# A change to a kernel

A Trainium2 kernel in raw Bass. Each change is traced through the code before it is run; then its result is given, and at the end why.

## The inputs

From the reference program:

~~~python
kernel_name = 'mk_flamingo_gated_d1_seqx_r4_5d6da5'
~~~

The reference program's inputs, by name, type and shape:

~~~text
x: float32 [4, 1024, 256]
ctx_1024: float32 [4, 154, 256]
g_xattn: float32 [1]
g_ffn: float32 [1]
L0_xattn_Wk: float32 [256, 256]
L0_xattn_Wv: float32 [256, 256]
L0_xattn_Wq: float32 [256, 256]
L0_xattn_Wo: float32 [256, 256]
L0_xattn_p_params: float32 [16, 9]
L0_ffn_gate_w: float32 [8, 256]
L0_ffn_correction_bias: float32 [8]
L0_ffn_Wg: float32 [8, 256, 128]
L0_ffn_Wu: float32 [8, 256, 128]
L0_ffn_Wd: float32 [8, 128, 256]
L0_ffn_Wg_s: float32 [256, 128]
L0_ffn_Wu_s: float32 [256, 128]
L0_ffn_Wd_s: float32 [128, 256]
~~~

## The kernel

This version passes the check below. Parts that the changes do not touch are left out, as marked.

~~~python
from contextlib import ExitStack
import concourse.bass as bass
import numpy as np
from concourse import mybir
F32 = mybir.dt.float32
F32R = mybir.dt.float32r
ALU = mybir.AluOpType
ACT = mybir.ActivationFunctionType
AX_X = mybir.AxisListType.X
# ... lines 10 to 19 stand in the diff
HALF = 512
NSTK = H // 2
PAIR = 2 * KL
SW = PAIR + 2 * DIST
# ... lines 24 to 26 left out
NEG = -1e30
# ... lines 28 to 64 left out
def attention(nc, outer, ctx, x1, tg, t):
    def sb(name, shape, dt=F32, where=ctx):
        return where.enter_context(nc.sbuf_tensor(name, shape, dt))
    def sem(name):
        return outer.enter_context(nc.semaphore(name))
    TU = NT // 2
    gates = sb("gates", [P, 2], where=outer)
    wo = sb("wo", [P, 2, D], where=outer)
    va = sb("va", [P, H, 32], where=outer)
    vb = sb("vb", [P, NG, 4, 32], where=outer)
    ex = sb("ex", [P, 2, 5, HALF], where=outer)
# ... lines 76 to 84 left out
    def con(name, p0=0, p1=P):
        lo, hi = CONST[name]
        return cst[p0:p1, lo:hi]
# ... lines 88 to 91 left out
    idr, cmask = sb("idr", [P, P], F32R), sb("cmask", [P, P], F32R)
    ctxb = sb("ctxb", [P, C, KPAD])
    stats, mv = sb("stats", [P, TU, 6]), sb("mv", [P, TU, 2])
    veps, rstd = sb("veps", [P, TU]), sb("rstd", [P, TU])
    km = sb("km", [96, NSTK, SW], F32R)
    ks = sb("ks", [P, NSTK, PAIR], F32R)
# ... lines 98 to 108 stand in the diff
    raws = (raw_first, raw)
    wq = raw[:, 0, :].rearrange("p (c d) -> p c d", c=C)
    den_d = nc.dram_tensor("den_d", (4, NG * HALF), F32).ap()
    rden_d = nc.dram_tensor("rden_d", (4, NG * HALF), F32).ap()
    W = [ctx.enter_context(nc.psum_tensor(f"work{i}", [P, HALF], F32)) for i in range(2)]
    SM = ctx.enter_context(nc.psum_tensor("smax", [P, 3, HALF], F32))
    STP = ctx.enter_context(nc.psum_tensor("sT", [P, 2, HALF], F32))
    ST = [STP[:, i, :] for i in range(2)]
    MAX_BANKS = [SM[:, i, :] for i in range(3)]
    M_START = MAX_BANKS + ST
    OT = ctx.enter_context(nc.psum_tensor("oT", [P, HALF], F32))
    x_in, w_in, c_in = [sem(f"x_in{i}") for i in range(B)], sem("w_in"), sem("ctx_in")
    wk_in, kv_in, x_first = sem("wk_in"), sem("wv_wo_in"), sem("x_first_half_in")
    const_set, pool_set, wq_set, rel_set = sem("const_set"), sem("pool_set"), sem("wq_set"), sem("rel_set")
    rel_step = sem("rel_step")
    waited = sem("waited")
    g_set = sem("g_set")
    stat_s, mv_s, veps_s, rstd_s, xn_s = sem("stat"), sem("mv"), sem("veps"), sem("rstd"), sem("xn")
    xT_ps, xT_hi, work_free = sem("xT_ps"), sem("xT_hi"), sem("work_free")
    k_ps, kp_s, kh_s, kl_s, v_ps = sem("k_ps"), sem("kp"), sem("k_hi"), sem("k_lo"), sem("v_ps")
    kh_first = sem("k_hi_first_batch")
# ... lines 130 to 138 stand in the diff
    at_s, y_ps = sem("at"), sem("y_ps")
    NI = 20
    NW0, NWORK = 13, 18
    FIRST_USE, K_USE, X_USE, V_USE, Q_USE, M_USE, Y_USE = (0, 11), 0, (3, 11), 5, (6, 13), (8, 15), (9, 16)
# ... lines 143 to 171 stand in the diff
    def batches(eng, unit):
# ... lines 173 to 184 left out
    def sync(sp, load_weights):
        for dst, src in ((cst[:], t["cst"][:, 0:NKEPT]), (raw[:, 1, 0:2 * P], t["cst"][:, NKEPT:NKEPT + 2 * P])):
            sp.dma_start(dst, src).then_inc(w_in, 16)
        sp.dma_start(x1[:, 0:TU, :], t["x"][0][:, 0:TU, :]).then_inc(x_first, 16)
        for dst, src in ((raw[:, 0, :], t["wq"].rearrange("p c d -> p (c d)")), (rel[:], t["rel"]), (gates[:], t["gates"])):
# ... lines 190 to 198 left out
        def q_stack(h, part):
            n = slice(h * HALF, (h + 1) * HALF)
            for r, src in enumerate((qh, ql, qh)):
                for i in (2 * part, 2 * part + 1):
                    sp.dma_start(qs[32 * r:32 * r + 32, i::4, n].bitcast(F32),
                                 src[32 * i:32 * i + 32, :, :].bitcast(F32)).then_inc(qs_in[h][part], 16)
# ... lines 205 to 215 stand in the diff
            sp.dma_start(den_d.rearrange("j (g n) -> j g n", g=NG), kept[HD::32, :, :]).then_inc(den_out, 16)
# ... lines 217 to 228 left out
        def unit(b, h, carry, ahead):
# ... lines 230 to 241 left out
            if h == 1 and ahead:
                sp.wait_ge(kl_s, 2 * (b + 2))
                sp.nop().then_inc(waited, 1)
# ... lines 245 to 254 stand in the diff
                sp.wait_ge(st_ps, NI * u + 15)
# ... lines 256 to 264 left out
        for part in range(2):
            q_stack(0, part)
        sp.wait_ge(v_ps, 1)
        sp.wait_ge(kl_s, 2)
# ... lines 269 to 275 stand in the diff
        batches(sp, unit)
        divisors(2 * B - 1, 1)
# ... lines 278 to 285 stand in the diff
            nc.gpsimd.tensor_tensor(veps[:], mv[:, :, 1], con("eps"), ALU.add).then_inc(veps_s, 1)
            pool.wait_ge(veps_s, u + 1)
            nc.gpsimd.tensor_tensor(rstd[:], veps[:], con("mhalf"), ALU.pow).then_inc(rstd_s, 1)
        def divide(u, h):
            pool.wait_ge(rden_in, 128 * (u + 1))
            pool.wait_ge(shift_in, 64 * (u + 1))
            pool.nop().then_inc(waited, 1)
            for g in range(2):
                nc.gpsimd.tensor_tensor(at[:, g, :], raws[h][:, g, :], at[:, g, :], ALU.mult).then_inc(at_s, 1)
        def short_chunk(b):
# ... lines 296 to 302 stand in the diff
            pool.wait_ge(work_free, use + 1)
            pool.nop().then_inc(waited, 1)
            nc.gpsimd.tensor_copy(va[:, :, 0:HD], vs[:, 0:D].rearrange("p (h d) -> p h d", h=H)).then_inc(v_s, 1)
            strip = con("strip").unsqueeze(1).unsqueeze(3).broadcast_to([P, NG, 4, HD])
# ... lines 307 to 350 stand in the diff
                rstd_of(u + 2)
# ... lines 352 to 361 stand in the diff
        rstd_of(1)
        short_chunk(0)
        values(7)
        near(0, True)
        batches(pool, unit)
        return lambda: divide(2 * B - 1, 1)
    def scalar(act):
# ... lines 369 to 372 left out
        def constants_late():
            nc.scalar.copy(cmask[:], raw[:, 1, P:2 * P]).then_inc(const_set, 1)
            act.wait_ge(rel_set, 3)
            for r, src in enumerate((relh, relh, rell)):
                nc.scalar.copy(km[32 * r:32 * r + 32, :, PAIR:SW],
# ... lines 378 to 384 stand in the diff
                               con("head", 96, 128).rearrange("p (s j) -> p s j", j=2)[:, par::2, :].unsqueeze(3)
                               .broadcast_to([32, NG, 2, K1])).then_inc(const_set, 1)
            nc.scalar.copy(ks[96:128, :, :].rearrange("p s (j k) -> p s j k", j=2),
                           con("head", 96, 128).rearrange("p (s j) -> p s j", j=2).unsqueeze(3)
                           .broadcast_to([32, NSTK, 2, KL])).then_inc(const_set, 1)
        def x_hi(u, use, chunks=range(C)):
            for c in chunks:
                act.wait_ge(xT_ps, 2 * u + c + 1)
                nc.scalar.copy(xth[:, c, :], W[(use + c) % 2][:]).then_inc(xT_hi, 1)
# ... lines 394 to 405 stand in the diff
            for j in range(2):
                nc.scalar.mul(km[:, stk, j * KL:(j + 1) * KL], kp[:, stk, :], con("odd", 0, 96)[:, j:j + 1])\
                    .then_inc(kh_first, 1)
        def q_out(u, use, chunks=range(C)):
# ... lines 410 to 421 stand in the diff
                act.wait_ge(at_s, 2 * (u - 1))
            nc.scalar.copy(raws[h][:, g, :], OT[:]).then_inc(raw_s, 1)
        def unit(b, h, carry, ahead):
# ... lines 425 to 435 stand in the diff
                    x_hi(u + 2, NW0 + X_USE[h], (i - 6,))
                if i == 11 and ahead:
                    for part in range(2):
# ... lines 439 to 450 stand in the diff
                    k_hi(b + 1, (i - 14,))
# ... lines 452 to 454 left out
        constants_late()
# ... lines 456 to 471 stand in the diff
        last_one.then_inc(pool_set, 1)
        def tile_stats(b, h, tiles=range(TU)):
            for i in tiles:
                nc.vector.bn_stats(stats[:, i, :], x1[:, b * NT + TU * h + i, :]).then_inc(stat_s, 1)
# ... lines 476 to 489 left out
        def x_lo(u, use, chunks=range(C)):
# ... lines 491 to 494 left out
        def q_lo(u, use, chunks=range(C)):
            for c in chunks:
                dve.wait_ge(q_hi, 2 * u + c + 1)
                nc.vector.tensor_tensor(ql[:, c, :], W[(use + c) % 2][:], qh[:, c, :], ALU.subtract)\
                    .then_inc(work_free, 1)
# ... lines 500 to 512 left out
        def k_lo_first(part):
            stk = slice(K_PARTS[part].start, K_PARTS[part].stop)
# ... lines 515 to 517 left out
                done = nc.vector.scalar_tensor_tensor(lo, kp[64:96, stk, :], con("odd", 64, 96)[:, j:j + 1], lo,
                                                      ALU.mult, ALU.subtract)
                if part == 2:
                    done.then_inc(kl_s, 1)
        def k_lo(b, heads):
            for j in heads:
                lo = km[64:96, :, j * KL:(j + 1) * KL]
                dve.wait_ge(kh_s, 2 * (b - 1) + j + 1)
                nc.vector.scalar_tensor_tensor(lo, kp[64:96, :, :], con("odd", 64, 96)[:, j:j + 1], lo,
                                               ALU.mult, ALU.subtract).then_inc(kl_s, 1)
# ... lines 528 to 575 stand in the diff
                .then_inc(nmh_s, 1)
            dve.wait_ge(nmh_s, 2 * b + h + 1)
            nc.vector.scalar_tensor_tensor(nm[:, r, H:2 * H], mx[:, r, :], -1.0, nm[:, r, 0:H],
# ... lines 579 to 589 stand in the diff
            dve.wait_ge(den_in, 16 * (u + 1))
            nc.vector.reciprocal(dent[:], dent[:]).then_inc(rden_s, 1)
        def residual(b, h, pr, use):
            dve.wait_ge(y_ps, 2 * (2 * b + h) + pr + 1)
            tile = b * NT + TU * h + 2 * pr
            xs = x1[:, bass.ds(tile, 2), :]
            nc.vector.scalar_tensor_tensor(xs, W[use % 2][:].rearrange("p (t d) -> p t d", t=2), tg[:, 0:1], xs,
                                           ALU.mult, ALU.add).then_inc(work_free, 1)
        def unused(n, b, use):
            dve.wait_ge(work_free, NW0 + NWORK * b + use)
            dve.sem_inc(work_free, n)
# ... lines 601 to 610 stand in the diff
                if i == 2 and ahead:
                    norm_stats(b + 1, h)
                if i in K_READ and ahead and h == 0:
                    part = K_READ.index(i)
                    k_in(b + 1, NW0 + K_USE + part, part)
                if i == 4 and ahead:
# ... lines 617 to 644 stand in the diff
                    if carry:
# ... lines 646 to 657 left out
        for j in range(2):
            nc.vector.tensor_scalar(relm[:, j, :], reld[:], con("odd")[:, j:j + 1], None, ALU.mult)
            last_one = nc.vector.tensor_scalar(relh[:, j, :], reld[:], con("odd")[:, j:j + 1], None, ALU.mult)
# ... lines 661 to 674 left out
        v_in(0, 7, True)
# ... lines 676 to 693 stand in the diff
        batches(dve, unit)
        def last_residual():
            for pr in range(2):
                residual(B - 1, 1, pr, NW0 + pr)
        return lambda: reciprocals(2 * B - 1), last_residual
    def tensor(pe):
        pe.wait_ge(w_in, 5 * 16)
        pe.wait_ge(wq_set, 2)
        ident = idr[:].bitcast(F32)
# ... lines 703 to 706 left out
        START = NWORK - NW0
        def transposes(u, b, use, chunks=range(C)):
            for c in chunks:
# ... lines 710 to 713 left out
                for j in range(TU):
                    last_one = nc.tensor.transpose(w[:, j * P:(j + 1) * P], xn[:, j, c * P:(c + 1) * P], ident)
                last_one.then_inc(xT_ps, 1)
        def keys(b, use_b, use, stacks=range(NSTK)):
            for s in stacks:
# ... lines 719 to 722 left out
                for c in range(C):
                    last_one = nc.tensor.matmul(W[(NW0 + use + part) % 2][0:96, k * KL:(k + 1) * KL], wk[:, c, s, :],
# ... lines 725 to 727 left out
        def values_in(b, use_b, use, parts=range(5)):
            for part in parts:
# ... lines 730 to 732 left out
                w = W[(NW0 + use) % 2]
                j = part - 1
                for c in range(C):
# ... lines 736 to 742 stand in the diff
                    last_one.then_inc(v_ps, 1)
        def queries(use_b, x_use, use, pieces=range(4)):
            for m, c in (divmod(piece, C) for piece in pieces):
                if c == 0:
                    pe.wait_ge(work_free, NW0 + NWORK * use_b + x_use + 2)
                    pe.wait_ge(work_free, NW0 + NWORK * use_b + use + m - 1)
                w = W[(NW0 + use + m) % 2]
                for k, (wa, xa) in enumerate(((wql, xth), (wqh, xtl), (wqh, xth))):
                    last_one = nc.tensor.matmul(w[:], wa[:, c, m * P:(m + 1) * P], xa[:, c, :],
                                                start=(c == 0 and k == 0), stop=(c == C - 1 and k == 2))
# ... lines 753 to 784 stand in the diff
            u = 2 * b + h
            g, i = divmod(step, 5)
            if not (start and step < 2):
                pe.wait_ge(exp_s, NI * u + step - 1)
# ... lines 789 to 820 stand in the diff
            pe.wait_ge(exp_s, NI * u + 5 * g + 4 + short)
            if not short:
                if not (start and g == 0):
                    pe.wait_ge(raw_s, NG * u + g)
# ... lines 825 to 834 stand in the diff
        def project(b, h, pr, use_b, use):
            pe.wait_ge(at_s, 2 * (2 * b + h + 1))
            w = work(use_b, use)
            for k in range(2):
                j = 2 * pr + k
                for g in range(2):
                    last_one = nc.tensor.matmul(w[:, k * D:(k + 1) * D], at[:, g, j * P:(j + 1) * P], wo[:, g, :],
                                                start=(g == 0), stop=(g == 1))
            last_one.then_inc(y_ps, 1)
        def unit(b, h, carry, ahead):
            u = 2 * b + h
            start = h == 0 and not carry
            for i in range(NI):
# ... lines 848 to 860 left out
                if i in (8, 9) and ahead and h == 0:
# ... lines 862 to 871 stand in the diff
        pe.wait_ge(wk_in, 16)
        keys(0, -1, START + 4)
# ... lines 874 to 895 stand in the diff
            values(B - 1, 1, NG - 1, short)
        def finish():
            for pr in range(2):
# ... lines 899 to 901 left out
def experts(nc, ctx, x1, tg, t, out, attend):
    (attend_sync, attend_gpsimd, attend_scalar, attend_vector, attend_tensor, scores_done, exp_done, raw_done,
     residual_done) = attend
    def sb(name, shape, dt=F32):
        return ctx.enter_context(nc.sbuf_tensor(name, shape, dt))
    def sem(name):
        return ctx.enter_context(nc.semaphore(name))
# ... lines 909 to 911 left out
    XW = 2 * C * I + D
    wx = sb("wx", [P, NE1, XW])
    cst = sb("cst2", [P, NCONST])
    def con(name, p0=0, p1=P):
        lo, hi = CONST[name]
        return cst[p0:p1, lo:hi]
# ... lines 918 to 926 left out
    rows = sb("rows", [32 + E, HALF])
# ... lines 928 to 940 left out
    R = 3
    sg = sb("sg", [P, R, HALF])
    hh, hl = sb("hh", [P, R, HALF], F32R), sb("hl", [P, R, HALF], F32R)
    def bank(name):
        return ctx.enter_context(nc.psum_tensor(name, [P, HALF], F32))
    PY = [bank("py0"), bank("py1")]
    PG = [bank("pg0"), bank("pg1")]
    PM = bank("pm")
# ... lines 949 to 958 left out
    waited = sem("waited_b")
# ... lines 960 to 1219 left out
        ident = con("ident")
# ... lines 1221 to 1352 left out
~~~

## The check

Each version is built for the chip and then run in the instruction-level simulator with its race detector on. The run must end, and the outputs must be finite and agree with the reference within bounds. A version can fail by a data race, a semaphore race, a deadlock, NaN or inf, wrong values, a read of memory that it has not written, or a refusal by the build. The simulator fills memory that was never written with NaN and refuses most reads of bytes that still belong to an earlier tile. The race detector takes semaphore waits and drains, with what follows from them, as order. Queue order serves between TensorE's matmuls and transposes, except in the row-tile case below; on another engine it does not order a compute instruction's write after an earlier compute instruction's read, whatever the distance. It also counts as data races, when nothing orders them, two engines on one PSUM bank and 32-partition quadrant, reads included; two matmuls from different row tiles of one tiling mode into one bank and quadrant; and two Pool instructions in which different Q7 cores both read or both write the same 16 partitions, the cores being counted from each operand's start partition. A wait on an engine's compute instruction covers its earlier compute instructions. Most reads of SBUF or PSUM bytes last written under another tensor's name are refused, padding included.

## Change 1, to the kernel above

~~~diff
--- before.py
+++ after.py
@@ -10,10 +10,12 @@
 P = 128
 B, S, D = 4, 1024, 256
 KL = 154
-K1 = KL - P
 KPAD = 160
 H, HD = 16, 16
 DIST = 4
+KM = P - DIST
+K1 = KL - KM
+ND = 7
 E, I = 8, 128
 NT = S // P
 C = D // P
@@ -98,11 +100,13 @@
     k2 = sb("k2", [P, NSTK, P], F32R)
     qs = sb("qs", [P, NSTK, S], F32R)
     vs = sb("vs", [P, D + 64])
-    sx = sb("sx", [P, 2, NSTK, SW])
-    relc, rotc, relr = sb("relc", [P, H, DIST]), sb("rotc", [P, H, 4, DIST]), sb("relr", [P, H, 4])
-    d0, d1 = sb("d0", [P, H, P]), sb("d1", [P, H, 32])
-    kp = d0[0:96, :, :].rearrange("p h k -> p (h k)")[:, 0:NSTK * KL].rearrange("p (s k) -> p s k", s=NSTK)
-    tp = sb("tp", [P, H, 32])
+    kp = sb("kp", [96, NSTK, KL])
+    relc, rotc = sb("relc", [P, 2 * H, DIST]), sb("rotc", [P, 2 * H, 4, DIST])
+    relr = sb("relr", [P, 2 * H, 4])
+    relr_h, relr_l = sb("relr_h", [P, 2 * H, 4], F32R), sb("relr_l", [P, 2 * H, 4], F32R)
+    d0 = [sb(f"d0{part}", [P, H, P], F32R) for part in ("h", "l")]
+    d0s = [sb(f"d0s{part}", [P, H, 32], F32R) for part in ("h", "l")]
+    d1 = [sb(f"d1{part}", [P, H, 32], F32R) for part in ("h", "l")]
     mx, nm = sb("mx", [P, NT, H]), sb("nm", [P, NT, 2 * H])
     mt = sb("mt", [2 * H, HALF], F32R)
     raw_first = sb("raw_first", [P, NG, HALF])
@@ -130,9 +134,8 @@
     q_ps, q_hi = sem("q_ps"), sem("q_hi")
     ks_in, k2_s, v_s = [sem(f"ks_in{g}") for g in range(NG)], sem("k2"), sem("v")
     qs_in, ms_in = [[sem(f"qs_in{h}{part}") for part in range(2)] for h in range(2)], sem("ms_in")
-    sm_ps, sx_s, mx_s = sem("scores_ps"), sem("sx"), sem("mx")
-    relc_s, d_s, sadd_s, sub_s = sem("relc"), sem("d"), sem("sadd"), sem("sub")
-    sub0_s = sem("sub0")
+    sm_ps, mx_s = sem("scores_ps"), sem("mx")
+    relc_s, d_s = sem("relc"), sem("d")
     nmh_s, nm_s, mT_ps, mT_s = sem("nm_hi"), sem("nm"), sem("mT_ps"), sem("mT")
     st_ps, exp_s, pv_ps, raw_s = sem("sT_ps"), sem("exp"), sem("pv_ps"), sem("raw")
     shift_in, den_out, den_in, rden_s, rden_out, rden_in = sem("shift_in"), sem("den_out"), sem("den_in"), sem("rden"), sem("rden_out"), sem("rden_in")
@@ -143,29 +146,28 @@
     K_PARTS = (range(0, 3), range(3, 6), range(6, 8))
     K_READ = (3, 4, 5)
     NM = TU * NSTK // 2
-    NEAR = NM
-    ORDER = ((0, 0), (0, 1), (2, 0), (2, 1), (1, 0), (1, 1), (0, 2), (0, 3),
-             (1, 2), (1, 3), (2, 2), (2, 3), (3, 0), (3, 1), (3, 2), (3, 3))
-    SECOND = 6
-    SEEK = ((2, 1, 2, 1, 2, 2, 1, 1, 1, 2, 1), (1, 1, 1, 1, 1, 2, 1, 1, 1, 2, 2, 1, 1))
+    PASS = (((2, 0), (2, 1), (3, 0), None, (3, 1), (2, 2), (2, 3), (3, 2), (3, 3),
+             (1, 0), (1, 1), (1, 2), (1, 3), (0, 0), (0, 1), (0, 2), (0, 3)),
+            ((0, 0), (0, 1), (1, 0), (1, 1), (2, 0), (2, 1), (0, 2), (0, 3),
+             (1, 2), (1, 3), (2, 2), (2, 3), (3, 0), (3, 1), (3, 2), (3, 3)))
+    REL = PASS[0].index(None)
+    SECOND = (REL, 6)
+    SEEK = ((1, 1, 1, 1, 2, 2, 1, 0, 1, 1, 1, 1, 0, 1, 1, 2), (1, 1, 1, 1, 1, 2, 1, 1, 1, 2, 2, 1, 1))
+    M_STEP = (15, 17)
     RING = 3
-    PER_MAX = 3 * NM
-    TILE0, TILE1 = (7, 8, 9, 9), (11, 12, 13)
+    PER_MAX, PER_PASS = 4 * NM, 4 * NM + 2
     def sought(h, step):
         return range(sum(SEEK[h][:step]), sum(SEEK[h][:step + 1]))
     def m_tile(h, p):
-        return TU * h + ORDER[p][0]
-    def m_stacks(p):
-        s = 2 * (0, 2, 1, 3)[ORDER[p][1]]
-        return slice(s, s + 2)
-    def is_near(h, q):
-        return h == 0 and ORDER[q // 2][0] < 2
-    def copied(q):
-        return sum(is_near(0, i) for i in range(q))
+        return TU * h + PASS[h][p][0]
+    def m_stack_of(h, q):
+        return 2 * (0, 2, 1, 3)[PASS[h][q // 2][1]] + q % 2
+    def is_rel(h, q):
+        return PASS[h][q // 2] is None
     def reduced(h, q):
-        return sum(not is_near(h, i) for i in range(q))
-    def near_copied(tile):
-        return copied(2 * max(p for p in range(NM) if ORDER[p][0] == tile) + 2)
+        return sum(not is_rel(h, i) for i in range(q))
+    def first_of(tile):
+        return min(p for p in range(len(PASS[0])) if PASS[0][p] is not None and PASS[0][p][0] == tile)
     def body(unit, b, first=False, last=False):
         unit(b, 0, not first, not last)
         unit(b, 1, True, not last)
@@ -205,11 +207,6 @@
         def k_stack(g):
             sp.dma_start(ks[0:96, 2 * g:2 * g + 2, :].bitcast(F32), km[:, 2 * g:2 * g + 2, 0:PAIR].bitcast(F32))\
                 .then_inc(ks_in[g], 16)
-        def m_stack(b, h):
-            q0 = HALF // 2 if h == 0 else 0
-            sp.wait_ge(mT_s, 2 * b + h + 1)
-            sp.dma_start(qs[96:128, :, h * HALF + q0:(h + 1) * HALF].bitcast(F32),
-                         mt[:, q0:HALF].unsqueeze(1).broadcast_to([32, NSTK, HALF - q0]).bitcast(F32)).then_inc(ms_in, 16)
         def divisors(u, h):
             kept = raws[h]
             sp.wait_ge(raw_s, NG * (u + 1))
@@ -245,10 +242,6 @@
                 for g in range(2):
                     sp.wait_ge(st_ps, NI * u + 5 * (g + 1))
                     k_stack(g)
-            if h == 0:
-                m_stack(b, 1)
-            elif ahead:
-                m_stack(b + 1, 0)
             if ahead:
                 sp.wait_ge(work_free, NW0 + NWORK * b + Q_USE[h] + 2)
                 sp.nop().then_inc(waited, 1)
@@ -269,7 +262,6 @@
         for g in range(NG):
             k_stack(g)
         sp.dma_start(ctxb[:], t["ctx"][1]).then_inc(c_in, 16)
-        m_stack(0, 0)
         sp.wait_ge(work_free, 12)
         for part in range(2):
             q_stack(1, part)
@@ -278,8 +270,9 @@
     def gpsimd(pool):
         nc.gpsimd.memset(va[:], 0.0).then_inc(pool_set, 1)
         nc.gpsimd.memset(vb[:], 0.0).then_inc(pool_set, 1)
-        nc.gpsimd.memset(tp[:], 0.0).then_inc(pool_set, 1)
         nc.gpsimd.memset(k2[:].bitcast(F32), 0.0).then_inc(pool_set, 1)
+        for part, rest in zip(d0s, (NEG, 0.0)):
+            nc.gpsimd.memset(part[:].bitcast(F32), rest).then_inc(pool_set, 1)
         pool.wait_ge(w_in, 5 * 16)
         def rstd_of(u):
             pool.wait_ge(mv_s, TU * (u + 1))
@@ -296,7 +289,7 @@
             pool.wait_ge(kl_s, 2 * (b + 1))
             pool.nop().then_inc(waited, 1)
             for par in range(2):
-                src = km[:, par::2, 0:PAIR].rearrange("p s (j k) -> p s j k", j=2)[:, :, :, P:KL]
+                src = km[:, par::2, 0:PAIR].rearrange("p s (j k) -> p s j k", j=2)[:, :, :, KM:KL]
                 dst = k2[0:96, par::2, :].rearrange("p s (q k) -> p s q k", q=4)[:, :, 2 * par:2 * par + 2, 0:K1]
                 nc.gpsimd.tensor_copy(dst, src).then_inc(k2_s, 1)
         def values(use):
@@ -307,44 +300,45 @@
             nc.gpsimd.tensor_tensor(vb[:, :, :, 0:HD], strip,
                                     vs[:, D:D + 64].rearrange("p (g d) -> p g d", g=NG).unsqueeze(2)
                                     .broadcast_to([P, NG, 4, HD]), ALU.mult).then_inc(v_s, 1)
-        def near(b, start, between=None):
-            for i, (dt, band, width) in enumerate(((d0, "band0", P), (d1, "band1", 32))):
-                n = 6 * b + 3 * i
-                pool.wait_ge(sx_s, NEAR * b + near_copied(i))
-                if i == 0 and not start:
-                    pool.wait_ge(sadd_s, 7 * b)
-                if not (i == 0 and start):
-                    pool.wait_ge(d_s, 4 * b + 2 * i)
-                pool.nop().then_inc(waited, 1)
-                src = sx[:, i, :, PAIR:SW].rearrange("p s (j d) -> p s j d", j=2)
-                nc.gpsimd.tensor_copy(relc[:].rearrange("p (s j) d -> p s j d", j=2), src).then_inc(relc_s, 1)
-                pool.wait_ge(relc_s, 2 * b + i + 1)
-                rot = con("rot").rearrange("p (r d) -> p r d", r=4).unsqueeze(1).broadcast_to([P, H, 4, DIST])
-                nc.gpsimd.tensor_tensor(rotc[:], relc[:].unsqueeze(2).broadcast_to([P, H, 4, DIST]), rot,
-                                        ALU.mult).then_inc(rel_step, 1)
-                pool.wait_ge(rel_step, n + 1)
-                nc.gpsimd.tensor_tensor(rotc[:, :, :, 0:2], rotc[:, :, :, 0:2], rotc[:, :, :, 2:4],
-                                        ALU.add).then_inc(rel_step, 1)
-                pool.wait_ge(rel_step, n + 2)
-                nc.gpsimd.tensor_tensor(relr[:], rotc[:, :, :, 0], rotc[:, :, :, 1], ALU.add).then_inc(rel_step, 1)
-                pool.wait_ge(rel_step, n + 3)
-                for half in (slice(0, H // 2), slice(H // 2, H)) if i == 0 else (slice(0, H),):
-                    heads = half.stop - half.start
-                    nc.gpsimd.tensor_tensor(
-                        dt[:, half, :].rearrange("p h (a r) -> p h a r", r=4),
-                        relr[:, half, :].unsqueeze(2).broadcast_to([P, heads, width // 4, 4]),
-                        con(band).rearrange("p (a r) -> p a r", r=4).unsqueeze(1)
-                        .broadcast_to([P, heads, width // 4, 4]), ALU.mult).then_inc(d_s, 1)
-            pool.wait_ge(d_s, 4 * b + 3)
-            nc.gpsimd.tensor_tensor(d1[:], d1[:], con("causal1").unsqueeze(1).broadcast_to([P, H, 32]),
+        def near(b, start):
+            n = 5 * b
+            pool.wait_ge(relc_s, 2 * (b + 1))
+            if not start:
+                pool.wait_ge(st_ps, NI * (2 * b - 1))
+            pool.nop().then_inc(waited, 1)
+            shape = [P, 2 * H, 4, DIST]
+            rot = con("rot").rearrange("p (r d) -> p r d", r=4).unsqueeze(1).broadcast_to(shape)
+            nc.gpsimd.tensor_tensor(rotc[:], relc[:].unsqueeze(2).broadcast_to(shape), rot, ALU.mult).then_inc(rel_step, 1)
+            pool.wait_ge(rel_step, n + 1)
+            nc.gpsimd.tensor_tensor(rotc[:, :, :, 0:2], rotc[:, :, :, 0:2], rotc[:, :, :, 2:4], ALU.add).then_inc(rel_step, 1)
+            pool.wait_ge(rel_step, n + 2)
+            nc.gpsimd.tensor_tensor(relr[:], rotc[:, :, :, 0], rotc[:, :, :, 1], ALU.add).then_inc(rel_step, 1)
+            pool.wait_ge(rel_step, n + 3)
+            pool.nop().then_inc(waited, 1)
+            nc.gpsimd.tensor_copy(relr_h[:], relr[:]).then_inc(rel_step, 1)
+            pool.wait_ge(rel_step, n + 4)
+            nc.gpsimd.tensor_tensor(relr_l[:], relr[:], relr_h[:], ALU.subtract).then_inc(rel_step, 1)
+            pool.wait_ge(rel_step, n + 5)
+            def banded(out, part, tile, band, width):
+                nc.gpsimd.tensor_tensor(
+                    out.rearrange("p h (a r) -> p h a r", r=4),
+                    part[:, tile * H:(tile + 1) * H, :].unsqueeze(2).broadcast_to([P, H, width // 4, 4]),
+                    con(band).rearrange("p (a r) -> p a r", r=4).unsqueeze(1).broadcast_to([P, H, width // 4, 4]),
+                    ALU.mult).then_inc(d_s, 1)
+            banded(d1[0][:], relr_h, 1, "band1", 32)
+            pool.wait_ge(d_s, ND * b + 1)
+            nc.gpsimd.tensor_tensor(d1[0][:], d1[0][:], con("causal1").unsqueeze(1).broadcast_to([P, H, 32]),
                                     ALU.add).then_inc(d_s, 1)
-            keys = sx[:, 0, :, 0:PAIR].rearrange("p s (j k) -> p s j k", j=2)[:, :, :, 0:P]
-            largest = mx[:, 0, :].rearrange("p (s j) -> p s j", j=2).unsqueeze(3).broadcast_to([P, NSTK, 2, P])
-            for i, half in enumerate((slice(0, NSTK // 2), slice(NSTK // 2, NSTK))):
-                pool.wait_ge(sadd_s, 7 * b + 3 + i)
-                nc.gpsimd.tensor_tensor(keys[:, half], keys[:, half], largest[:, half], ALU.subtract).then_inc(sub0_s, 1)
-            if between is not None:
-                divide(between, 0)
+            banded(d1[1][:], relr_l, 1, "band1", 32)
+            banded(d0[0][:], relr_h, 0, "band0", P)
+            banded(d0[1][:], relr_l, 0, "band0", P)
+            pool.wait_ge(d_s, ND * b + 4)
+            nc.gpsimd.tensor_tensor(d0s[0][:, :, 0:DIST], d0[0][:, :, KM:P],
+                                    cmask[:, KM:P].bitcast(F32).unsqueeze(1).broadcast_to([P, H, DIST]),
+                                    ALU.add).then_inc(d_s, 1)
+            pool.wait_ge(d_s, ND * b + 5)
+            pool.nop().then_inc(waited, 1)
+            nc.gpsimd.tensor_copy(d0s[1][:, :, 0:DIST], d0[1][:, :, KM:P]).then_inc(d_s, 1)
         def unit(b, h, carry, ahead):
             u = 2 * b + h
             if ahead:
@@ -352,10 +346,11 @@
             if carry and h == 0:
                 pool.wait_ge(pv_ps, NG * u)
                 values(NW0 + NWORK * (b - 1) + V_USE)
-            if carry and not (h == 1 and ahead):
+            if h == 1 and ahead:
+                near(b + 1, False)
+            if carry:
                 divide(u - 1, 1 - h)
             if h == 1 and ahead:
-                near(b + 1, False, u - 1)
                 pool.wait_ge(st_ps, NI * (u + 1))
                 short_chunk(b + 1)
         rstd_of(0)
@@ -378,7 +373,7 @@
                                src[0:32, :, :].rearrange("p j d -> p (j d)").unsqueeze(1)
                                .broadcast_to([32, NSTK, 2 * DIST])).then_inc(const_set, 1)
         def selectors():
-            act.wait_ge(pool_set, 4)
+            act.wait_ge(pool_set, 6)
             for par in range(2):
                 nc.scalar.copy(k2[96:128, par::2, :].rearrange("p s (q k) -> p s q k", q=4)
                                [:, :, 2 * par:2 * par + 2, 0:K1],
@@ -394,12 +389,12 @@
         def k_hi(b, heads):
             if 0 in heads:
                 act.wait_ge(kp_s, 3 * (b + 1))
-                act.wait_ge(sm_ps, 4 * NM * b)
+                act.wait_ge(sm_ps, PER_PASS * b)
                 act.wait_ge(k2_s, 2 * b)
                 for g in range(NG):
                     act.wait_ge(ks_in[g], 16 * b)
             for j in heads:
-                nc.scalar.mul(km[:, :, j * KL:(j + 1) * KL], kp, con("odd", 0, 96)[:, j:j + 1]).then_inc(kh_s, 1)
+                nc.scalar.mul(km[:, :, j * KL:(j + 1) * KL], kp[:], con("odd", 0, 96)[:, j:j + 1]).then_inc(kh_s, 1)
         def k_hi_first(part):
             stk = slice(K_PARTS[part].start, K_PARTS[part].stop)
             act.wait_ge(kp_s, part + 1)
@@ -410,12 +405,18 @@
             for c in chunks:
                 act.wait_ge(q_ps, 2 * u + c + 1)
                 nc.scalar.copy(qh[:, c, :], W[(use + c) % 2][:]).then_inc(q_hi, 1)
-        def near(b, p, banks=MAX_BANKS):
-            for k in range(2):
-                q = 2 * p + k
-                act.wait_ge(sm_ps, 4 * NM * b + q + 1)
-                nc.scalar.copy(sx[:, m_tile(0, p), m_stacks(p).start + k, :], banks[q % len(banks)][:, 0:SW])\
-                    .then_inc(sx_s, 1)
+        def rel_out(b, banks=MAX_BANKS):
+            if not (isinstance(b, int) and b == 0):
+                act.wait_ge(d_s, ND * b)
+            for tile in range(2):
+                q = 2 * REL + tile
+                act.wait_ge(sm_ps, PER_PASS * b + q + 1)
+                nc.scalar.copy(relc[:, tile * H:(tile + 1) * H, :].rearrange("p h d -> p (h d)"),
+                               banks[q % len(banks)][:, 0:H * DIST]).then_inc(relc_s, 1)
+        def m_stack(b, h):
+            act.wait_ge(mT_s, 2 * b + h + 1)
+            act.dma_start(qs[96:128, :, h * HALF:(h + 1) * HALF].bitcast(F32),
+                          mt[:].unsqueeze(1).broadcast_to([32, NSTK, HALF]).bitcast(F32)).then_inc(ms_in, 16)
         def raw_out(u, h, g):
             act.wait_ge(pv_ps, NG * u + g + 1)
             if not (isinstance(u, int) and u < 2):
@@ -425,11 +426,13 @@
             u = 2 * b + h
             for i in range(NI):
                 g = i // 5
-                q0 = P if h == 0 and i % 5 == 4 else 0
+                rows = KM if i % 5 < 4 else P
+                q0 = KM if h == 0 and i % 5 == 4 else 0
                 if i % 5 == 0 and not (h == 0 and not carry and g < 2):
                     act.wait_ge(pv_ps, NG * u + g - 1)
                 act.wait_ge(st_ps, NI * u + i + 1)
-                nc.scalar.activation(ex[:, g % 2, i % 5, q0:HALF], ST[i % 2][:, q0:HALF], ACT.Exp).then_inc(exp_s, 1)
+                nc.scalar.activation(ex[0:rows, g % 2, i % 5, q0:HALF], ST[i % 2][0:rows, q0:HALF], ACT.Exp)\
+                    .then_inc(exp_s, 1)
                 if i == 4 and carry:
                     raw_out(u - 1, 1 - h, 3)
                 if i in (6, 7) and ahead:
@@ -439,12 +442,10 @@
                         act.wait_ge(qs_in[1 - h][part], 16 * 6 * (b + h + 1))
                 if i in (11, 13) and ahead:
                     q_out(u + 2, NW0 + Q_USE[h], ((i - 11) // 2,))
-                if ahead and h == 1:
-                    if i == 0:
-                        act.wait_ge(sub_s, 3 * (b + 1))
-                    for p in sought(0, i):
-                        if m_tile(0, p) < 2:
-                            near(b + 1, p)
+                if ahead and h == 1 and REL in sought(0, i):
+                    rel_out(b + 1)
+                if i == M_STEP[h] and (h == 0 or ahead):
+                    m_stack(b + h, 1 - h)
                 if i in (9, 14, 19):
                     raw_out(u, h, i // 5 - 1)
                 if ahead and h == 0 and i in (14, 15):
@@ -456,16 +457,15 @@
         for part in range(3):
             k_hi_first(part)
         x_hi(1, 8)
-        for p in range(NM):
-            if m_tile(0, p) < 2:
-                near(0, p, M_START)
+        rel_out(0, M_START)
         for part in range(2):
             act.wait_ge(qs_in[0][part], 16 * 6)
         q_out(1, 10)
+        m_stack(0, 0)
         batches(act, unit)
         raw_out(2 * B - 1, 1, 3)
     def vector(dve):
-        dve.wait_ge(pool_set, 4)
+        dve.wait_ge(pool_set, 2)
         nc.vector.memset(va[:, :, HD:HD + 1], 1.0)
         for j in range(4):
             last_one = nc.vector.memset(vb[32 * j:32 * j + K1, :, j, HD:HD + 1], 1.0)
@@ -528,48 +528,15 @@
         def maximum(b, h, p, banks=MAX_BANKS):
             for k in range(2):
                 q = 2 * p + k
-                stk = m_stacks(p).start + k
-                dve.wait_ge(sm_ps, 2 * NM * (2 * b + h) + q + 1)
+                stk = m_stack_of(h, q)
+                keys = P if h == 0 and m_tile(h, p) == 0 else KL
+                dve.wait_ge(sm_ps, PER_PASS * b + 2 * len(PASS[0]) * h + q + 1)
                 nc.vector.reduce_max(mx[:, m_tile(h, p), 2 * stk:2 * stk + 2],
-                                     banks[q % len(banks)][:, 0:PAIR].rearrange("p (j k) -> p j k", j=2), AX_X)\
-                    .then_inc(mx_s, 1)
-        def by_stack(ap):
-            return ap.rearrange("p (s j) k -> p s j k", j=2)
-        def over(ap, n):
-            return ap.rearrange("p (s j) -> p s j", j=2).unsqueeze(3).broadcast_to([P, NSTK, 2, n])
-        HALVES = (slice(0, NSTK // 2), slice(NSTK // 2, NSTK))
-        def tile0(b, part):
-            half = HALVES[part % 2]
-            keys = sx[:, 0, half, 0:PAIR].rearrange("p s (j k) -> p s j k", j=2)[:, :, :, 0:P]
-            if part < 2:
-                dve.wait_ge(d_s, 4 * b + part + 1)
-                nc.vector.tensor_tensor(keys, keys, by_stack(d0[:])[:, half], ALU.add).then_inc(sadd_s, 1)
-            else:
-                dve.wait_ge(sadd_s, 7 * b + part - 1)
-                nc.vector.reduce_max(mx[:, 0, 2 * half.start:2 * half.stop].rearrange("p (s j) -> p s j", j=2), keys,
-                                     AX_X).then_inc(sadd_s, 1)
-        def tile1(b, part):
-            keys = sx[:, 1, :, 0:PAIR].rearrange("p s (j k) -> p s j k", j=2)
-            if part == 0:
-                dve.wait_ge(d_s, 4 * b + 4)
-                nc.vector.tensor_tensor(keys[:, :, :, P - DIST:KL], keys[:, :, :, P - DIST:KL],
-                                        by_stack(d1[:, :, 0:K1 + DIST]), ALU.add).then_inc(sadd_s, 1)
-            elif part < 3:
-                half = HALVES[part - 1]
-                dve.wait_ge(sadd_s, 7 * b + 5)
-                nc.vector.reduce_max(mx[:, 1, 2 * half.start:2 * half.stop].rearrange("p (s j) -> p s j", j=2),
-                                     keys[:, half], AX_X).then_inc(sadd_s, 1)
-            else:
-                dve.wait_ge(sadd_s, 7 * b + 7)
-                for half in HALVES:
-                    nc.vector.tensor_tensor(keys[:, half, :, 0:P], keys[:, half, :, 0:P],
-                                            over(mx[:, 1, :], P)[:, half], ALU.subtract).then_inc(sub_s, 1)
-                    if half.start == 0:
-                        nc.vector.tensor_tensor(by_stack(tp[:, :, 0:K1]), keys[:, :, :, P:KL], over(mx[:, 1, :], K1),
-                                                ALU.subtract).then_inc(sub_s, 1)
+                                     banks[q % len(banks)][:, 0:PAIR].rearrange("p (j k) -> p j k", j=2)[:, :, 0:keys],
+                                     AX_X).then_inc(mx_s, 1)
         def minus_max(b, h, start=False):
-            r = slice(2 if h == 0 else TU, TU * (h + 1))
-            dve.wait_ge(mx_s, PER_MAX * b + (NM if h == 0 else PER_MAX))
+            r = slice(TU * h, TU * (h + 1))
+            dve.wait_ge(mx_s, PER_MAX * b + 2 * NM * (h + 1))
             if not start:
                 dve.wait_ge(mT_ps, 2 * b + h)
             nc.vector.scalar_tensor_tensor(nm[:, r, 0:H].bitcast(F32R), mx[:, r, :], -2.0, mx[:, r, :], ALU.mult, ALU.add)\
@@ -579,11 +546,10 @@
                                            ALU.mult, ALU.subtract).then_inc(nm_s, 1)
         def max_out(b, h, use, start=False):
             u = 2 * b + h
-            q0 = HALF // 2 if h == 0 else 0
             dve.wait_ge(mT_ps, u + 1)
             if not start:
                 dve.wait_ge(ms_in, 16 * u)
-            nc.vector.tensor_copy(mt[:, q0:HALF], W[use % 2][0:32, q0:HALF]).then_inc(mT_s, 1)
+            nc.vector.tensor_copy(mt[:], W[use % 2][0:32, :]).then_inc(mT_s, 1)
             dve.wait_ge(mT_s, u + 1)
             nc.vector.nop().then_inc(work_free, 1)
         def reciprocals(u):
@@ -601,10 +567,9 @@
         def unit(b, h, carry, ahead):
             u = 2 * b + h
             mb, mh = b + h, 1 - h
-            diagonal = h == 1 and ahead
             for i in range(NI):
                 for p in sought(mh, i):
-                    if h == 0 or ahead and m_tile(mh, p) >= 2:
+                    if h == 0 or ahead and p != REL:
                         maximum(mb, mh, p)
                 if i in (0, 1) and ahead:
                     tile_stats(b + 1, h, (2 * i, 2 * i + 1))
@@ -617,28 +582,21 @@
                     normalised(b + 1, h)
                 if i in (7, 8) and ahead:
                     x_lo(u + 2, NW0 + X_USE[h], (i - 7,))
-                for part in range(4):
-                    if diagonal and i == TILE0[part]:
-                        tile0(b + 1, part)
                 if i == 10 and ahead and h == 0:
                     v_in(b + 1, NW0 + V_USE, False)
-                if i == 10 and carry:
+                if i == 8 and carry:
                     reciprocals(u - 1)
-                if diagonal and i in TILE1:
-                    tile1(b + 1, TILE1.index(i))
-                if i == 13 and (h == 0 or ahead):
-                    minus_max(mb, mh)
                 if i in (12, 14) and ahead:
                     q_lo(u + 2, NW0 + Q_USE[h], ((i - 12) // 2,))
                 if i == 12 and not ahead:
                     unused(M_USE[h] - FIRST_USE[h], b, FIRST_USE[h])
-                if i == 15:
+                if i == M_STEP[h] - 1 and (h == 0 or ahead):
+                    minus_max(mb, mh)
+                if i == M_STEP[h]:
                     if h == 0 or ahead:
                         max_out(mb, mh, NW0 + M_USE[h])
                     else:
                         unused(1, b, M_USE[h])
-                    if diagonal:
-                        tile1(b + 1, 3)
                 if h == 0 and ahead and i in (15, 16):
                     k_lo(b + 1, (i - 15,))
                 if i in (18, 19):
@@ -676,18 +634,13 @@
         k_lo_first(1)
         k_lo_first(2)
         x_lo(1, 8)
-        for p in range(NM):
-            if m_tile(0, p) >= 2:
+        for p in range(len(PASS[0])):
+            if p != REL:
                 maximum(0, 0, p, M_START)
-        q_lo(1, 10)
-        for part in range(2):
-            tile0(0, part)
+            if p == first_of(1) - 1:
+                q_lo(1, 10)
         minus_max(0, 0, start=True)
         max_out(0, 0, 12, start=True)
-        for part in range(2, 4):
-            tile0(0, part)
-        for part in range(4):
-            tile1(0, part)
         for i in range(1, B):
             dve.wait_ge(x_in[i], 16)
         dve.wait_ge(g_set, 1)
@@ -736,7 +689,7 @@
                     if part == 0:
                         nc.tensor.matmul(w[:, 0:D], ctxb[:, c, 0:P], wv[:, c, :], start=(c == 0), stop=(c == C - 1))
                     else:
-                        last_one = nc.tensor.matmul(w[32 * j:32 * j + 32, D:D + 64], ctxb[:, c, P:KPAD],
+                        last_one = nc.tensor.matmul(w[32 * j:32 * j + 32, D:D + 64], ctxb[:, c, KM:KM + 32],
                                                     wv[:, c, :].rearrange("p (g j d) -> p g j d", g=NG, j=4)[:, :, j, :],
                                                     start=(c == 0), stop=(c == C - 1))
                 if part == 4:
@@ -753,32 +706,53 @@
                 if c == C - 1:
                     last_one.then_inc(q_ps, 1)
         def max_scores(b, h, p, k):
-            if p in (0, SECOND) and k == 0:
-                pe.wait_ge(qs_in[h][p // SECOND], 16 * 6 * (b + 1))
+            if p in (0, SECOND[h]) and k == 0:
+                pe.wait_ge(qs_in[h][int(p > 0)], 16 * 6 * (b + 1))
             if h == 0 and p == 0 and k == 0:
                 pe.wait_ge(kl_s, 2 * (b + 1))
             q = 2 * p + k
             if q == 0:
-                pe.wait_ge(mx_s, PER_MAX * b + NM * h)
-            elif q >= RING and is_near(h, q - RING):
-                pe.wait_ge(sx_s, NEAR * b + copied(q - RING + 1))
+                pe.wait_ge(mx_s, PER_MAX * b + 2 * NM * h)
+            elif q >= RING and is_rel(h, q - RING):
+                pe.wait_ge(relc_s, 2 * b + q - RING - 2 * REL + 1)
             elif q >= RING:
-                pe.wait_ge(mx_s, PER_MAX * b + NM * h + reduced(h, q - RING + 1))
-            stack_scores(m_tile(h, p), p, k, MAX_BANKS[q % RING])
-        def stack_scores(tile, p, k, bank):
-            width = SW if tile < 2 else PAIR
-            s = m_stacks(p).start + k
-            last_one = nc.tensor.matmul(bank[:, 0:width], qs[0:96, s, tile * P:(tile + 1) * P], km[:, s, 0:width],
+                pe.wait_ge(mx_s, PER_MAX * b + 2 * NM * h + reduced(h, q - RING + 1))
+            if h == 0 and k == 0:
+                near_ready(b, p)
+            stack_scores(b, h, q, MAX_BANKS[q % RING])
+        def near_ready(b, p):
+            if p == first_of(1):
+                pe.wait_ge(d_s, ND * b + 3)
+            if p == first_of(0):
+                pe.wait_ge(d_s, ND * (b + 1))
+        def stack_scores(b, h, q, bank):
+            if is_rel(h, q):
+                tile = q % 2
+                for s in range(NSTK):
+                    last_one = nc.tensor.matmul(bank[:, 2 * DIST * s:2 * DIST * (s + 1)],
+                                                qs[0:96, s, tile * P:(tile + 1) * P], km[:, s, PAIR:SW],
+                                                start=True, stop=True)
+                last_one.then_inc(sm_ps, 1)
+                return
+            s = m_stack_of(h, q)
+            tile = m_tile(h, q // 2)
+            last_one = nc.tensor.matmul(bank[:, 0:PAIR], qs[0:96, s, tile * P:(tile + 1) * P], km[:, s, 0:PAIR],
                                         start=True, stop=True)
+            both = bank[:, 0:PAIR].rearrange("p (j k) -> p j k", j=2)
             if tile == 0:
-                last_one = nc.tensor.matmul(bank[:, 0:PAIR].rearrange("p (j k) -> p j k", j=2)[:, :, 0:P], idr[:],
-                                            cmask[:].unsqueeze(1).broadcast_to([P, 2, P]), start=False, stop=True,
-                                            skip_group_check=True)
+                for add in (cmask[:, 0:P].unsqueeze(1).broadcast_to([P, 2, P]), d0[0][:, 2 * s:2 * s + 2, :],
+                            d0[1][:, 2 * s:2 * s + 2, :]):
+                    last_one = nc.tensor.matmul(both[:, :, 0:P], idr[:], add, start=False, stop=True,
+                                                skip_group_check=True)
+            elif tile == 1:
+                for part in d1:
+                    last_one = nc.tensor.matmul(both[:, :, KM:KL], idr[:], part[:, 2 * s:2 * s + 2, 0:K1],
+                                                start=False, stop=True, skip_group_check=True)
             last_one.then_inc(sm_ps, 1)
         def max_T(b, h, use_b, use):
             w = work(use_b, use)
             pe.wait_ge(nm_s, 2 * b + h + 1)
-            for j in range(2 - 2 * h, TU):
+            for j in range(TU):
                 last_one = nc.tensor.transpose(w[0:32, j * P:(j + 1) * P], nm[:, TU * h + j, :], ident)
             last_one.then_inc(mT_ps, 1)
         def score(b, h, step, start):
@@ -789,32 +763,32 @@
             if step == 0:
                 pe.wait_ge(ms_in, 16 * (u + 1))
             if h == 0:
-                if step == 0:
-                    pe.wait_ge(sub0_s, 2 * b + 1)
-                    pe.wait_ge(sub_s, 3 * b + 2)
-                if step == 2 * 5:
-                    pe.wait_ge(sub0_s, 2 * (b + 1))
-                    pe.wait_ge(sub_s, 3 * (b + 1))
                 if i == 0:
                     pe.wait_ge(ks_in[g], 16 * (b + 1))
                 if step == 4:
                     pe.wait_ge(k2_s, 2 * (b + 1))
             out = ST[step % 2]
-            q0 = HALF // 2 if h == 0 else 0
-            q = slice(h * HALF + q0, (h + 1) * HALF)
+            def add(q, keys, corrections):
+                for part in corrections:
+                    last = nc.tensor.matmul(out[0:keys, q], part, idr[:, q.start % P:(q.stop - 1) % P + 1], start=False,
+                                            stop=True, skip_group_check=True)
+                return last
             if i < 4:
                 s, j = divmod(4 * g + i, 2)
+                last_one = nc.tensor.matmul(out[0:KM, :], ks[:, s, j * KL:j * KL + KM],
+                                            qs[:, s, h * HALF:(h + 1) * HALF], start=True, stop=True)
                 if h == 0:
-                    for k in range(2):
-                        nc.tensor.transpose(out[:, k * P:(k + 1) * P], sx[:, k, s, j * KL:j * KL + P], ident)
-                last_one = nc.tensor.matmul(out[:, q0:HALF], ks[:, s, j * KL:j * KL + P], qs[:, s, q], start=True,
-                                            stop=True)
+                    last_one = add(slice(0, P), KM, [cmask[:, 0:KM]] + [part[:, 4 * g + i, 0:KM] for part in d0])
             else:
+                q0 = KM if h == 0 else 0
+                for k in range(2):
+                    last_one = nc.tensor.matmul(out[:, q0:HALF], k2[:, 2 * g + k, :],
+                                                qs[:, 2 * g + k, h * HALF + q0:(h + 1) * HALF],
+                                                start=(k == 0), stop=(k == 1))
                 if h == 0:
-                    nc.tensor.transpose(out[:, P:2 * P], tp[:, 4 * g:4 * g + 4, :].rearrange("p h k -> p (h k)"), ident)
-                for k in range(2):
-                    last_one = nc.tensor.matmul(out[:, q0:HALF], k2[:, 2 * g + k, :], qs[:, 2 * g + k, q],
-                                                start=(k == 0), stop=(k == 1))
+                    heads = slice(4 * g, 4 * g + 4)
+                    add(slice(KM, P), P, [part[:, heads, :] for part in d0s])
+                    last_one = add(slice(P, 2 * P), P, [part[:, heads, :] for part in d1])
             last_one.then_inc(st_ps, 1)
         def values(b, h, g, short, start=False):
             u = 2 * b + h
@@ -825,10 +799,10 @@
                 if h == 0 and g == 0:
                     pe.wait_ge(v_s, 2 * (b + 1))
                 for j in range(4):
-                    nc.tensor.matmul(OT[32 * j:32 * j + 32, :], va[:, 4 * g + j, :], ex[:, g % 2, j, :],
+                    nc.tensor.matmul(OT[32 * j:32 * j + 32, :], va[0:KM, 4 * g + j, :], ex[0:KM, g % 2, j, :],
                                      start=True, stop=True)
             else:
-                q0 = P if h == 0 else 0
+                q0 = KM if h == 0 else 0
                 nc.tensor.matmul(OT[:, q0:HALF], vb[:, g, :, :].rearrange("p j d -> p (j d)"),
                                  ex[:, g % 2, 4, q0:HALF], start=False, stop=True, skip_group_check=True)\
                     .then_inc(pv_ps, 1)
@@ -862,10 +836,10 @@
                     values_in(b + 1, b, V_USE, ((0, 1), (2, 3, 4))[i - 8])
                 if i in (9, 10, 11, 12) and ahead:
                     queries(b, X_USE[h], Q_USE[h], (i - 9,))
-                if i == 15 and (h == 0 or ahead):
+                if i == M_STEP[h] and (h == 0 or ahead):
                     max_T(b + h, 1 - h, b, M_USE[h])
-                if carry and i in ((19,) if h == 1 and not ahead else (17, 19)):
-                    for pr in (range(2) if h == 1 and not ahead else ((i - 17) // 2,)):
+                if carry and i in ((19,) if h == 1 and not ahead else (18, 19)):
+                    for pr in (range(2) if h == 1 and not ahead else (i - 18,)):
                         project(b - 1 + h, 1 - h, pr, b, Y_USE[h] + pr)
         transposes(0, -1, START)
         queries(-1, START, START + 2)
@@ -874,22 +848,24 @@
         pe.wait_ge(kv_in, 2 * 16)
         values_in(0, -1, START + 7)
         transposes(1, -1, START + 8)
-        pe.wait_ge(pool_set, 5)
+        pe.wait_ge(pool_set, 6)
         pe.wait_ge(const_set, 8)
-        for p in range(NM):
-            if p in (0, SECOND):
-                pe.wait_ge(qs_in[0][p // SECOND], 16 * 6)
+        for p in range(len(PASS[0])):
+            if p in (0, SECOND[0]):
+                pe.wait_ge(qs_in[0][int(p > 0)], 16 * 6)
             if p == 0:
                 pe.wait_ge(kl_s, 2)
+            near_ready(0, p)
+            if p == first_of(1):
+                queries(-1, START + 8, START + 10)
             for k in range(2):
                 q = 2 * p + k
                 last = q - len(M_START)
-                if last >= 0 and is_near(0, last):
-                    pe.wait_ge(sx_s, copied(last + 1))
+                if last >= 0 and is_rel(0, last):
+                    pe.wait_ge(relc_s, last - 2 * REL + 1)
                 elif last >= 0:
                     pe.wait_ge(mx_s, reduced(0, last + 1))
-                stack_scores(m_tile(0, p), p, k, M_START[q % len(M_START)])
-        queries(-1, START + 8, START + 10)
+                stack_scores(0, 0, q, M_START[q % len(M_START)])
         max_T(0, 0, -1, START + 12)
         batches(pe, unit)
         for short in range(2):
~~~

### Trace

1. The hunks, in order.
- Constants: `K1` becomes 154−124=30, with `KM`=124 and `ND`=7.
- Buffers: `sx` and `tp` go. `kp` gets its own tensor. `d0` and `d1` become high/low F32R pairs, and `d0s` is a new such pair. `relc`, `rotc`, `relr` are doubled.
- Semaphores: `sx_s`, `sadd_s`, `sub_s`, `sub0_s` go.
- Tables: `PASS` has 17 entries for h=0, with `None` at index 3. `SEEK`, `M_STEP` and `PER_PASS`=66 are new.
- SP loses `m_stack`; ACT gains it.
- Pool: new memsets, a new `near`, `divide` called after `near` and not inside it.
- ACT: `rel_out`, 124-row exps, `pool_set` 6.
- DVE: maxima of all tiles, full `mt`, reciprocals at step 8.
- PE: correction matmuls in the max banks and in `ST`, key split at 124, projects at 18 and 19.

2. Tables. `SEEK[0]` sums 1+1+1+1+2+2+1+0+1+1+1+1+0+1+1+2 = 17; `SEEK[1]` sums to 16. Real pairs number 16 per half, so `mx_s` gains 32 per half and 64 per batch, which equals `PER_MAX`=4·16. `sm_ps` gains 34+32=66, which equals `PER_PASS`. Every h=1 wait is offset by `2 * len(PASS[0]) * h`=34. These agree.

3. Ring of max banks. REL holds q=6,7. At q=9, `is_rel(0, 6)` gives a wait on `relc_s` ≥ 2b+9−3−6+1=2b+1; q=10 gives 2b+2. Otherwise `reduced` skips the two rel entries. In the prologue `last`=6 and 7 wait for 1 and 2. At q=0 of the next pass, `mx_s` 32 covers DVE, and the ACT reads were covered at q=10. No bank is rewritten early.

4. Are all stacks present for the rel matmuls? `SECOND[0]`=3 waits for part 1 at p=3. Before it come pairs 0 and 1, meaning stacks 0, 1, 4, 5, exactly what part 0 fills by `i::4`. Eight matmuls of 8 columns give 64 = `H * DIST`. Each has `start=True`, which the Trainium skill's PSUM page says clears bits but not data; the columns are disjoint and none accumulates, so the values survive.

5. Pool's `near`. Rel steps run n+1..n+5, each waited. `d_s`: d1h 1, causal add 2, d1l 3, d0h 4, d0l 5, d0s 6 and 7. PE waits 7b+3 before p=9 (tile 1) and 7(b+1) before p=13 (tile 0). Could the next batch overwrite while PE reads? `near(b+1)` waits `st_ps` ≥ NI(2b+1), all scores of (b,0); max matmuls of b precede these on PE. Reads of `d0` by the d0s instructions are covered because PE waited for 7. `relc` is rewritten only after `d_s` 7(b+1), and `relr_h`/`relr_l` were last read before counts 4 and 5, both waited. Ordered.

6. First writes. Pool's `pool_set` increments are va, vb, k2 and two d0s: 5, plus the one from DVE: 6. DVE waits for 2 and increments afterwards, so its own increment cannot satisfy that wait. PE waits for 6 before the first max matmul; `sm_ps` then `relc_s` bring that to Pool, so the d0s memsets precede the column writes. Columns 4..31 of d0s keep −1e30 (high) and 0 (low): every byte used as a stationary operand is written.

7. Shapes in `score`. For i<4 the output is `out[0:124, :]`; `cmask[:, 0:KM]` and two `d0` slices give 124 rows, with `idr[:, 0:128]` moving. For i=4, q=slice(124,128) gives `idr[:, 124:128]`, four columns; q=slice(128,256) gives 0:128. The main matmul of the same bank sets the bits over those columns, so the corrections add. Exp reads 0:124 rows, and `va[0:KM]`, `ex[0:KM]` use only those. The i=4 exp starts at column 124, where k2's output starts.

8. Are the values right? Queries 124..127 with keys 124..127 take d0 plus causal; their k2 rows 4..31 get −1e30. Tile 1 gets `band1` at key 124, the same origin as the old add at `P - DIST`. Query 124 onward is included by `q0`=KM in both scores and values. `ctxb[:, c, 124:156]` lies inside 160. Rows 30 and 31 of each block have no max selector; the d1 pad there is a small band term or a mask, and meets zero vb rows. The padding of ctx is in left-out lines, but columns up to 160 were already consumed.

9. `kp` is no longer aliased with `d0`. Do DVE's `k_in` writes follow older reads? `k_lo` increments `kl_s`, PE waits for it before the next max pass, and DVE waits for that pass's `sm_ps`. ACT's reads were covered by `kh_s`, and in the first batch by `kh_first`. Closed by those waits.

10. Max path. Minus-max runs at 14 or 16, `max_T` and `max_out` at 15 or 17. `SEEK[1]` ends at step 12, `SEEK[0]` at 15. ACT blocks on `mT_s` after exp 15 (or 17); PE's `max_T` at that step needs `nm_s` and `work_free`, and DVE's earlier `q_lo` needs `q_hi` from ACT steps 11 and 13. `k_lo` at 15 comes after `max_out` on DVE. No cycle. `ms_in` guards `mt`; PE's transposes after older scores guard `qs[96:128]`. W uses keep the order Q, M, Y in both halves.

11. Does Pool stall PE? PE's step 13 needs `d_s`; Pool needs `relc_s` (ACT step 3, PE step 3) and finished scores of (b,0). Divide follows `near`, and its result is needed only at PE 18. Reciprocals at 8 come after that step's `maximum` and `x_lo`; they need `raw_out` from ACT step 4 and SP's divisors, whose place in `unit` is left out. Even a place behind `k_stack(1)` would need only score 9, which PE can reach.

12. Prologue. PE waits `d_s` 3, issues `queries`, then p=9. DVE runs `q_lo` after p=8, and ACT runs `rel_out` before `q_out`. q=18..21 need maxima only up to q=16, already done. `work_free` reaches 12 for SP's second stack, 13 after `max_out`.

13. Space shrinks: −20224 for sx against about +19776 of net additions elsewhere. Operands: Pool touches only SBUF with three free dimensions; matmul outputs are under 512 columns.

14. The riskiest new access is the d0/d0s rewrite across batches, closed by `pool.wait_ge(st_ps, NI * (2 * b - 1))`. Residual doubt lies in left-out SP and PE lines. A pass is expected.

Verdict before the run: it passes the check (chance of passing: 79 in 100).

### Result

The version passed the check. It also gave the right result on a Trainium2 chip.

## Why change 1 passed

A near version failed with a semaphore race:

~~~text
SemaphoreRace: Activation (I-952) waits for semaphore $110 pool_set >= 3, which can be met by Pool (I-529) (incremented it to 1), Pool (I-530) (incremented it to 2), Pool (I-531) (incremented it to 3) and also by Pool (I-529) (incremented it to 1), Pool (I-530) (incremented it to 2), DVE (I-1939) (incremented it to 6): on hardware the wait may pass after either.
~~~

From that version to this one:

~~~diff
--- before.py
+++ after.py
@@ -374,5 +374,5 @@
                                .broadcast_to([32, NSTK, 2 * DIST])).then_inc(const_set, 1)
         def selectors():
-            act.wait_ge(pool_set, 3)
+            act.wait_ge(pool_set, 6)
             for par in range(2):
                 nc.scalar.copy(k2[96:128, par::2, :].rearrange("p s (q k) -> p s q k", q=4)
~~~

The place that could most easily break is `pool_set`, raised by two engines. In order, Pool adds one each for `va`, `vb`, `k2` and the two `d0s` tensors: 5. DVE adds the sixth, but now after `dve.wait_ge(pool_set, 2)` instead of 4. From then on DVE's increment may arrive before Pool's third.

The near version had `act.wait_ge(pool_set, 3)` in `selectors`. Its message gives both ways to reach 3: Pool I-529, I-530, I-531, or Pool I-529, I-530 and DVE I-1939. By code order I-531 is the `k2` memset. In the second case ACT could write the selector rows `k2[96:128, ...]` while that memset is pending, and the zeros could land on them. That harm on a chip is inferred and not run.

The passing line, `act.wait_ge(pool_set, 6)`, equals the total, so no increment can stand in for another; PE's wait is also 6. DVE's wait for 2 is safe because its own increment comes later. In the kernel before the change, Pool made 4 increments and DVE waited for all 4 before adding its own, so ACT's wait for 4 had one meaning.

The rule, that one wait must not be reachable by different increments, comes from the check and the message; the counts come from the code.

The trace in hindsight. The forecast was right. Step 6 came nearest: it counted 5 Pool increments plus one from DVE and tested DVE's wait for 2 and PE's for 6. ACT's 6, listed in step 1, was never tested, though it is the one the near version breaks; step 14 put the main risk elsewhere.

Step 13, "matmul outputs are under 512 columns": `out[0:KM, :]` and `OT[32 * j:32 * j + 32, :]` are 512 wide, exactly one bank. Step 1 calls `SEEK` new: the table stood before the change, and only its first tuple differs. Step 11, "needed only at PE 18": `project` also runs at 19, and in the last h=1 unit only there; a later `raw_out` waits on `at_s` too.

Steps 8, 9, 11 and 12 rested partly on left-out lines. The pass settles their doubts for the simulator, and the right result on the chip agrees.

To carry over. When a change adds increments to a semaphore that two engines raise and lets one of them start earlier, list the increments by engine and check every waiter's threshold for a second set that reaches it; a wait for the full total has only one.
